# Regrouping the sampling hats by tap column and loading only the source columns each group can reach

A Trainium2 kernel in raw Bass, reviewed for correctness before it was run.

## The reference

~~~python
import numpy as np
import jax
import jax.numpy as jnp
def _softmax(x, axis=-1):
    return jax.nn.softmax(x, axis=axis)
def _gelu(x):
    return jax.nn.gelu(x, approximate=True)
def _silu(x):
    return jax.nn.silu(x)
def _sigmoid(x):
    return jax.nn.sigmoid(x)
def _layernorm(x, axis=-1, eps=1e-05):
    m = jnp.mean(x, axis=axis, keepdims=True)
    v = jnp.var(x, axis=axis, keepdims=True)
    return (x - m) / jnp.sqrt(v + eps)
def _scatter_add(tgt, idx, src, axis=0):
    return tgt.at[idx].add(src)
def _segment_sum(src, seg, n):
    return jax.ops.segment_sum(src, seg, n)
kernel_name = 'mk_conv_preact_d2_conv_nchw256_r2_dc9fe8'
def setup_inputs(seed: int=0):
    np.random.seed(seed)
    _w = jnp.asarray
    def _rec_inputs():
        import jax
        import jax.numpy as jnp
        _gk = jax.random.key(seed)
        x = -0.000125 + 0.9999 * jax.random.normal(jax.random.fold_in(_gk, 1), (2, 128, 128, 128), jnp.float32)
        return x
    x = _rec_inputs()
    def _L0_conv_setup():
        import jax, jax.numpy as jnp
        import numpy as np
        B, N, D = (2, 128, 128)
        key = jax.random.key(seed)
        ks = jax.random.split(key, 9)
        s = 1.0 / np.sqrt(D)
        return {'pair_repr': jax.random.normal(ks[0], (B, N, N, D), dtype=jnp.float32), 'Wa': jax.random.uniform(ks[1], (D, D), jnp.float32, -s, s), 'ba': jax.random.uniform(ks[2], (D,), jnp.float32, -s, s), 'Wb': jax.random.uniform(ks[3], (D, D), jnp.float32, -s, s), 'bb': jax.random.uniform(ks[4], (D,), jnp.float32, -s, s), 'Wg': jax.random.uniform(ks[5], (D, D), jnp.float32, -s, s), 'bg': jax.random.uniform(ks[6], (D,), jnp.float32, -s, s), 'Wo': jax.random.uniform(ks[7], (D, D), jnp.float32, -s, s), 'bo': jax.random.uniform(ks[8], (D,), jnp.float32, -s, s)}
    _L0_conv_all = _L0_conv_setup()
    _L0_conv_in = {k: v for k, v in _L0_conv_all.items() if k in ('Wa', 'ba', 'Wb', 'bb', 'Wg', 'bg', 'Wo', 'bo')}
    del _L0_conv_all
    def _L1_conv_setup():
        import jax, jax.numpy as jnp
        import numpy as np
        B, C, O, H, W = (8, 128, 128, 32, 32)
        K = 3
        def _bilinear_gather(x, py, px):
            Bb, Cc, Hh, Ww = x.shape
            y0f = jnp.floor(py)
            x0f = jnp.floor(px)
            wy = (py - y0f).reshape(Bb, 1, -1)
            wx = (px - x0f).reshape(Bb, 1, -1)
            y0 = y0f.astype(jnp.int32)
            x0 = x0f.astype(jnp.int32)
            flat = x.reshape(Bb, Cc, Hh * Ww)
            def gather(yi, xi):
                valid = (yi >= 0) & (yi < Hh) & (xi >= 0) & (xi < Ww)
                yc = jnp.clip(yi, 0, Hh - 1)
                xc = jnp.clip(xi, 0, Ww - 1)
                idx = (yc * Ww + xc).reshape(Bb, 1, -1)
                g = jnp.take_along_axis(flat, jnp.broadcast_to(idx, (Bb, Cc, idx.shape[-1])), axis=2)
                return g * valid.reshape(Bb, 1, -1).astype(x.dtype)
            v00 = gather(y0, x0)
            v01 = gather(y0, x0 + 1)
            v10 = gather(y0 + 1, x0)
            v11 = gather(y0 + 1, x0 + 1)
            return v00 * (1 - wy) * (1 - wx) + v01 * (1 - wy) * wx + v10 * wy * (1 - wx) + v11 * wy * wx
        key = jax.random.key(seed)
        k1, k2, k3 = jax.random.split(key, 3)
        x = jax.random.normal(k1, (B, C, H, W), dtype=jnp.float32)
        w_off = jax.random.normal(k2, (2 * K * K, C, K, K), dtype=jnp.float32) * 0.01
        b_off = jnp.zeros((2 * K * K,), dtype=jnp.float32)
        bound = float(np.sqrt(6.0 / (C * K * K + O * K * K)))
        w_def = jax.random.uniform(k3, (O, C, K, K), dtype=jnp.float32, minval=-bound, maxval=bound)
        return {'x': x, 'w_off': w_off, 'b_off': b_off, 'w_def': w_def}
    _L1_conv_all = _L1_conv_setup()
    _L1_conv_in = {k: v for k, v in _L1_conv_all.items() if k in ('w_off', 'b_off', 'w_def')}
    del _L1_conv_all
    return {'x': x, 'L0_conv_Wa': _L0_conv_in['Wa'], 'L0_conv_ba': _L0_conv_in['ba'], 'L0_conv_Wb': _L0_conv_in['Wb'], 'L0_conv_bb': _L0_conv_in['bb'], 'L0_conv_Wg': _L0_conv_in['Wg'], 'L0_conv_bg': _L0_conv_in['bg'], 'L0_conv_Wo': _L0_conv_in['Wo'], 'L0_conv_bo': _L0_conv_in['bo'], 'L1_conv_w_off': _L1_conv_in['w_off'], 'L1_conv_b_off': _L1_conv_in['b_off'], 'L1_conv_w_def': _L1_conv_in['w_def']}
def reference(x, L0_conv_Wa, L0_conv_ba, L0_conv_Wb, L0_conv_bb, L0_conv_Wg, L0_conv_bg, L0_conv_Wo, L0_conv_bo, L1_conv_w_off, L1_conv_b_off, L1_conv_w_def):
    import jax
    import jax.numpy as jnp
    def _L0_conv_ref(pair_repr, Wa, ba, Wb, bb, Wg, bg, Wo, bo):
        import jax, jax.numpy as jnp
        import numpy as np
        B, N, D = (2, 128, 128)
        a = pair_repr @ Wa + ba
        b = pair_repr @ Wb + bb
        g = jax.nn.sigmoid(pair_repr @ Wg + bg)
        ab = jnp.einsum('bijk,bikl->bijl', a, b)
        return g * ab @ Wo + bo
    def _L1_conv_ref(x, w_off, b_off, w_def):
        import jax, jax.numpy as jnp
        import numpy as np
        B, C, O, H, W = (8, 128, 128, 32, 32)
        K = 3
        def _bilinear_gather(x, py, px):
            Bb, Cc, Hh, Ww = x.shape
            y0f = jnp.floor(py)
            x0f = jnp.floor(px)
            wy = (py - y0f).reshape(Bb, 1, -1)
            wx = (px - x0f).reshape(Bb, 1, -1)
            y0 = y0f.astype(jnp.int32)
            x0 = x0f.astype(jnp.int32)
            flat = x.reshape(Bb, Cc, Hh * Ww)
            def gather(yi, xi):
                valid = (yi >= 0) & (yi < Hh) & (xi >= 0) & (xi < Ww)
                yc = jnp.clip(yi, 0, Hh - 1)
                xc = jnp.clip(xi, 0, Ww - 1)
                idx = (yc * Ww + xc).reshape(Bb, 1, -1)
                g = jnp.take_along_axis(flat, jnp.broadcast_to(idx, (Bb, Cc, idx.shape[-1])), axis=2)
                return g * valid.reshape(Bb, 1, -1).astype(x.dtype)
            v00 = gather(y0, x0)
            v01 = gather(y0, x0 + 1)
            v10 = gather(y0 + 1, x0)
            v11 = gather(y0 + 1, x0 + 1)
            return v00 * (1 - wy) * (1 - wx) + v01 * (1 - wy) * wx + v10 * wy * (1 - wx) + v11 * wy * wx
        x = jax.nn.relu(x)
        offset = jax.lax.conv_general_dilated(x, w_off, (1, 1), ((1, 1), (1, 1)), dimension_numbers=('NCHW', 'OIHW', 'NCHW')) + b_off[None, :, None, None]
        Bb, Cc, Hh, Ww = x.shape
        Ho, Wo = (offset.shape[2], offset.shape[3])
        K2 = K * K
        off = offset.reshape(Bb, K2, 2, Ho, Wo)
        ky, kx = jnp.meshgrid(jnp.arange(K), jnp.arange(K), indexing='ij')
        ky = ky.reshape(-1).astype(x.dtype)
        kx = kx.reshape(-1).astype(x.dtype)
        base_y = jnp.arange(Ho, dtype=x.dtype)[None, :, None] - 1.0 + ky[:, None, None]
        base_x = jnp.arange(Wo, dtype=x.dtype)[None, None, :] - 1.0 + kx[:, None, None]
        py = base_y + off[:, :, 0]
        px = base_x + off[:, :, 1]
        samp = _bilinear_gather(x, py, px).reshape(Bb, Cc, K2, Ho, Wo)
        out = jnp.einsum('bckhw,ock->bohw', samp, w_def.reshape(w_def.shape[0], Cc, K2))
        return out
    def _gn(v, G=32, eps=1e-05):
        B_, C_, H_, W_ = v.shape
        g = v.reshape(B_, G, C_ // G, H_, W_)
        m = jnp.mean(g, axis=(2, 3, 4), keepdims=True)
        s = jnp.var(g, axis=(2, 3, 4), keepdims=True)
        return ((g - m) / jnp.sqrt(s + eps)).reshape(v.shape)
    def _ln_c(v, eps=1e-06):
        m = jnp.mean(v, axis=1, keepdims=True)
        s = jnp.var(v, axis=1, keepdims=True)
        return (v - m) / jnp.sqrt(s + eps)
    def _ln_t(v, eps=1e-05):
        m = jnp.mean(v, axis=-1, keepdims=True)
        s = jnp.var(v, axis=-1, keepdims=True)
        return (v - m) / jnp.sqrt(s + eps)
    def _to_tokens(v):
        B_, C_, H_, W_ = v.shape
        return v.reshape(B_, C_, H_ * W_).transpose(0, 2, 1)
    def _from_tokens(t, like):
        B_, C_, H_, W_ = like.shape
        return t.transpose(0, 2, 1).reshape(B_, C_, H_, W_)
    x = x + _L0_conv_ref(_gn(x), L0_conv_Wa, L0_conv_ba, L0_conv_Wb, L0_conv_bb, L0_conv_Wg, L0_conv_bg, L0_conv_Wo, L0_conv_bo)
    x = x + _L1_conv_ref(_gn(x), L1_conv_w_off, L1_conv_b_off, L1_conv_w_def)
    return x
_drawn_inputs = setup_inputs
def setup_inputs(seed=0):
    import zlib
    import numpy as np
    out = dict(_drawn_inputs(seed))
    spreads = {'L1_conv_b_off': (0.0, 0.1)}
    factors = {'L0_conv_bg': 3.142}
    for name, (base, spread) in spreads.items():
        noise = np.random.default_rng([zlib.crc32(name.encode()), seed]).standard_normal(out[name].shape)
        drawn = base * np.exp(spread * noise) if base else spread * noise
        out[name] = jnp.asarray(drawn.astype(out[name].dtype))
    for name, factor in factors.items():
        out[name] = (out[name] * factor).astype(out[name].dtype)
    return out
~~~

## The kernel before

This version passed the check below.

Parts that the change does not touch are left out, as marked.

~~~python
from contextlib import ExitStack
import concourse.bass as bass
from concourse import mybir
IMGS, CH, HH, WW = 2, 128, 128, 128
P = 128
GC = 4
GROUPS = IMGS * CH // GC
GPI = CH // GC
FG = GC * WW
TAPS, NOFF = 9, 18
REACH = 2
MARGIN = REACH + 1
BR, WC = 4, 6
BPI = HH // BR
BANDS = IMGS * BPI
WINDOWS = -(-WW // WC)
LASTC = WW - (WINDOWS - 1) * WC
SRC_R, SRC_C = BR + 2 * MARGIN, WC + 2 * MARGIN
WPIX = SRC_R * SRC_C
PADR = HH + 2 * MARGIN
PADC = (WINDOWS - 1) * WC + SRC_C
BW = BR * WW
PAIRS = WINDOWS // 2
TGROUPS = -(-WINDOWS // 4)
BELOW_ALL = -1e30
EPS = 1e-5
TINY = 1e-30
ALU = mybir.AluOpType
ACT = mybir.ActivationFunctionType
AX = mybir.AxisListType
F32 = mybir.dt.float32
BF16 = mybir.dt.bfloat16
F16 = mybir.dt.float16
I32 = mybir.dt.int32
PART0, PART1, PART2, CONE = 0, 32, 64, 96
CROWS = 4
Y_ROWS, X_ROWS = SRC_R * TAPS, SRC_C * TAPS
RAW_AT = 96
CONST_AT = RAW_AT + NOFF
SUM_ROWS = CONST_AT + 3
TROWS = 3
CHUNK = TROWS * BW
IN_OFF = 16 * 3
IN_SELECT, SELECT_STEPS = 16 * 9, 8
BAND_STEPS, ROW_STEPS = 12, 2 + 4 * TAPS
ABG_STEPS = 11
W_STEPS = 16
FINAL_STEPS = 14
KROWS = CONE + CROWS
AXIS_ROWS = 32
OWN = 3 * TAPS
PIXEL_SCALE, WEIGHT_TOP = 128.0, 8192.0
DEF, OFF = 0, 1
# ... lines 54 to 66 left out
def preact_conv_kernel(nc, x, Wa, ba, Wb, bb, Wg, bg, Wo, bo, w_off, b_off, w_def,
                       ident_d, group_mask_d, select_d, select_all_d, coords_d, out):
    with ExitStack() as ctx:
        def sb(name, shape, dt=F32):
            return ctx.enter_context(nc.sbuf_tensor(name, shape, dt))
        def sem(name):
            return ctx.enter_context(nc.semaphore(name))
        x1_pad = nc.dram_tensor("x1_pad", [IMGS, CH, PADR, PADC], F32, kind="Internal").ap()
        hat_rows = [nc.dram_tensor("hat_y", [2, TROWS, SRC_R, CHUNK], F32, kind="Internal").ap(),
                    nc.dram_tensor("hat_x", [2, TROWS, SRC_C, CHUNK], F32, kind="Internal").ap()]
        pairs = [ctx.enter_context(nc.psum_tensor(f"pair{i}", [P, 2, 512], F32)) for i in range(2)]
        bank = [pairs[0][:, 0], pairs[0][:, 1], pairs[1][:, 0], pairs[1][:, 1]]
        bank += [ctx.enter_context(nc.psum_tensor(f"bank{i}", [P, 512], F32))[:]
                 for i in range(4, 8)]
        XR, BATCH = 8, 4
# ... lines 82 to 109 left out
        XA = 6
        weights = sb("weights", [P, 2, TAPS, BW])
        xg = (weights[:, 1].rearrange("p k c -> p (k c)")[:, 0:XR * FG]
              .rearrange("p (s c) -> p s c", s=XR))
        st6 = sb("st6", [P, XR, 6])
# ... lines 115 to 117 left out
        dev, dev2, vare, rstd, nbias = (sb(n, [P, BR2, BATCH])
                                        for n in ("dev", "dev2", "vare", "rstd", "nbias"))
        z = sb("z", [P, 2, PADC, SRC_R])
        xT, aT, gT, bm, gated = (z[:].rearrange("p s w r -> p (s w r)")[:, i * FG:(i + 1) * FG]
                                 for i in range(5))
        x_bo = sb("x_bo", [P, 2, FG])
        hy_all, hx_all = (sb(n, [P, TAPS, BW]) for n in ("hy_all", "hx_all"))
        hy_flat, hx_flat = (t[:].rearrange("p k c -> p (k c)") for t in (hy_all, hx_all))
        x1g = (hy_flat[:, 0:BATCH * GC * PADC]
               .rearrange("p (s f w) -> p s f w", s=BATCH, f=GC))
        pad_rows = hx_flat[:, 0:MARGIN * PADC]
        s6 = sb("s6", [P, BATCH, 6])
        mv1 = sb("mv1", [P, BR2, BATCH, 2])
# ... lines 131 to 134 left out
        vare2 = sb("vare2", [P, GROUPS])
        picked = sb("picked", [P, 2, IMGS, GPI])
        stats_c = sb("stats_c", [P, 2, IMGS])
        norm_c = sb("norm_c", [P, 2, IMGS])
        norm_band = sb("norm_band", [P, 2, IMGS, BPI])
        raw = sb("raw", [P, 2, SRC_R * PADC])
        z_hi, z_lo = (sb(n, [P, WW + 2, BR + 2], F16) for n in ("z_hi", "z_lo"))
        offs4 = sb("offs4", [P, BW])
        farthest = sb("farthest", [P, BANDS])
        dist = sb("dist", [P, 2, BW])
        hats = sb("hats", [P, 2, BW])
        w_work = [weights[:, 0].rearrange("p k c -> p (k c)")[:, 0:TAPS * P],
                  weights[:, 0].rearrange("p k c -> p (k c)")[:, TAPS * P:TAPS * (P + NOFF)]]
        w_flat = [w_defs[:].rearrange("p k c -> p (k c)"),
                  w_offs[:].rearrange("p k c -> p (k c)")]
        w_split = [w_work[0].rearrange("p (k c) -> p k c", k=TAPS),
                   w_work[1].rearrange("p (k c) -> p k c", k=TAPS)]
        w_his, w_los = ([both[0][:], both[1][:, :, 0:NOFF]]
                        for both in ((w_hi, woff_hi), (w_lo, woff_lo)))
        zT = sb("zT", [WPIX, 2, WINDOWS, P])
        samples_hi, samples_lo = (sb(n, [P, 2, TAPS, BW], F16)
                                  for n in ("samples_hi", "samples_lo"))
        res = x_bo
        y = sb("y", [P, 2, BW])
        select_all = sb("select_all", [P, NOFF, P], BF16)
        far_band = sb("far_band", [BANDS, 1])
        far_any = sb("far_any", [1, 1])
# ... lines 162 to 167 left out
        parts = sb("parts", [P, BW], BF16)
        offs, rest = hy_all[0:NOFF, 0], hy_all[0:NOFF, 1]
        row_in, row_z, row_zT = (hy_all[:, 2, i * P:(i + 1) * P] for i in range(3))
        far_dist, far_hats, far_weights = hx_all[:, 0:2], hx_all[:, 2:4], weights[:, 1, 0]
        samples = weights[:, 0]
        in_f32 = sem("in_f32")
        in_off = sem("in_off")
# ... lines 175 to 182 left out
        pad_set = sem("pad_set")
        pad_out = sem("pad_out")
        bn_done = sem("bn_done")
        mv_ready = sem("mv_ready")
# ... lines 187 to 202 left out
        g_done = sem("g_done")
        aT_ready = sem("aT_ready")
        bm_ready = sem("bm_ready")
        gT_ready = sem("gT_ready")
        ab_done = sem("ab_done")
        gated_ready = sem("gated_ready")
        o_done = sem("o_done")
        xbo_ready = sem("xbo_ready")
        x1_ready = sem("x1_ready")
        bn2_done = sem("bn2_done")
        mv1_ready = sem("mv1_ready")
        mv2_ready = sem("mv2_ready")
        final = sem("final")
        raw_in = [sem(f"raw_in{s}") for s in range(2)]
        res_in = [sem(f"res_in{s}") for s in range(2)]
        z_ready = sem("z_ready")
        z_hi_ready = sem("z_hi_ready")
        z_lo_ready = sem("z_lo_ready")
        off_done = sem("off_done")
        off_evicted = sem("off_evicted")
        located = sem("located")
        dist_ready = sem("dist_ready")
        reached = sem("reached")
        hat_out = [sem(f"hat_out{s}") for s in range(2)]
        hat_in = [sem(f"hat_in{g}") for g in range(TROWS)]
        hats_ready = sem("hats_ready")
        weights_ready = sem("weights_ready")
        z_turned = sem("z_turned")
        zT_a = sem("zT_a")
        zT_v = sem("zT_v")
        sampled = sem("sampled")
        samples_ready = sem("samples_ready")
        lows_ready = sem("lows_ready")
        scaling = sem("scaling")
        conv_done = sem("conv_done")
        y_ready = sem("y_ready")
        y_out = [sem(f"y_out{s}") for s in range(2)]
        far_step = sem("far_step")
        flags_ready = sem("flags_ready")
        waits_taken = sem("waits_taken")
        band_row_set = sem("band_row_set")
        g_raw_in, g_row_in, g_res_in, g_y_out = (sem(f"g_{n}") for n in ("raw_in", "row_in",
                                                                         "res_in", "y_out"))
        g_off_done, g_row_turned, g_coord_done, g_sampled, g_conv_done = (
            sem(f"g_{n}") for n in ("off_done", "row_turned", "coord_done", "sampled", "conv_done"))
        g_step, g_z_ready, g_coords_ready, g_row_ready, g_zT_ready = (
            sem(f"g_{n}") for n in ("step", "z_ready", "coords_ready", "row_ready", "zT_ready"))
        g_weights_ready, g_added, g_y_ready = (
            sem(f"g_{n}") for n in ("weights_ready", "added", "y_ready"))
        def after_wait(eng):
            eng.sem_inc(waits_taken, 1)
        def general(eng, band, per_band, at_start=None, before_image=None, before_band=None):
            eng.wait_ge(flags_ready, 2)
            needed = eng.value_load(any_flag[:], min_val=0, max_val=1)
            with eng.If(needed != 0):
                if at_start:
                    at_start()
                with eng.Fori(0, IMGS) as img:
                    if before_image:
                        before_image()
# ... lines 263 to 282 left out
        B_T, B_A, B_B, B_G, B_AB, B_O, B_ST, B_W = range(8)
        B_OFF, B_CONV, B_ZT, B_S = 2, 3, (4, 5), (6, 7)
# ... lines 285 to 289 left out
        def sampled_pair(b):
            return bank[B_S[b]][:, 0:TAPS * 2 * WC * BR].rearrange("p (k c) -> p k c", k=TAPS)
        ORDER = [(step[0], int(step[1:])) for step in (
            "k0 O0 s0 s1 Q0 k1 s2 T0 k2 s3 H0 T1 T2 k3 s4 T3 s5 T4 k4 T5 c0 s6 c1 z0 k5 s7 "
# ... lines 294 to 308 left out
        def _(sp):
# ... lines 310 to 315 left out
            for g in range(BATCH):
                load_x(g, g)
            for dst, src in ((w_abg[:, 0], Wa), (w_abg[:, 1], Wb), (w_abg[:, 2], Wg), (w_o[:], Wo),
                             (bias_a[:], ba.rearrange("(p a) -> p a", a=1)),
                             (bias_g[:], bg.rearrange("(p a) -> p a", a=1)),
                             (row_b[:], bb.rearrange("(a p) -> a p", a=1)),
                             (row_o[:], bo.rearrange("(a p) -> a p", a=1)),
                             (ident[:], ident_d), (group_mask[:], group_mask_d)):
                sp.dma_start(dst, src).then_inc(in_f32, 16)
            for g in range(BATCH, XR):
                load_x(g, g)
            sp.dma_start(w_offs[:], w_off).then_inc(in_off, 16)
            sp.wait_ge(const_set, 7)
            sp.dma_start(bias_off[0:NOFF, :],
                         b_off.rearrange("(p a) -> p a", a=1)).then_inc(in_off, 16)
            sp.dma_start(parts[CONE:KROWS, :], coords_d).then_inc(in_off, 16)
            sp.dma_start(w_defs[:], w_def).then_inc(in_def, 16)
            sp.dma_start(select_all[:], select_all_d).then_inc(in_def, 16)
            sp.wait_ge(select_set, 2)
            sp.dma_start(ramps[CONST_AT:SUM_ROWS, :], coords_d[0:3]).then_inc(in_select, 16)
            for axis, size in enumerate((SRC_R, SRC_C)):
                used = size * TAPS
                sp.dma_start(chosen[CONST_AT + 1 + axis:CONST_AT + 2 + axis, axis, 0:used],
                             coords_d[0:1, 0:used]).then_inc(in_select, 16)
                for g in range(TROWS):
                    at = g * TROWS * size
                    sp.dma_start(
                        chosen[CONST_AT:CONST_AT + 1, axis, at:at + TROWS * size]
                        .rearrange("p (o k) -> p o k", k=TROWS),
                        select_d[axis * AXIS_ROWS + OWN:axis * AXIS_ROWS + OWN + 1,
                                 g * TROWS:(g + 1) * TROWS, :]
                        .rearrange("p k (c r) -> p c r k", r=SRC_R)
                        [:, 0:(1, SRC_C)[axis], 0:(SRC_R, 1)[axis], :]
                        .rearrange("p c r k -> p (c r) k"),
                        allow_slow_non_contiguous=True).then_inc(in_select, 16)
            sp.wait_ge(pad_set, 1)
            for b in range(IMGS):
                for r in (0, PADR - MARGIN):
                    sp.dma_start(x1_pad[b, :, r:r + MARGIN, :].rearrange("c r w -> c (r w)"),
                                 pad_rows).then_inc(pad_out, 16)
            def store_x1(g, s):
                wait(sp, x1_ready, g + 1)
                sp.dma_start(x1_groups[bass.ds(g, 1), MARGIN:MARGIN + HH]
                             .rearrange("g r f w -> (g r) f w"),
                             x1g[:, s % BATCH]).then_inc(x1_out[s % BATCH], 16)
            def group(g, s):
                if isinstance(g, int) and g == 5:
                    sp.wait_ge(select_set, SELECT_STEPS - 1)
                    sp.dma_start(chosen[RAW_AT:RAW_AT + NOFF], chosen[0:NOFF]
                                 ).then_inc(in_select, 16)
                if not isinstance(g, int) or g + XR < GROUPS:
                    load_x(g + XR, s)
                if not isinstance(g, int) or g > 0:
                    store_x1(g - 1, (s - 1) % XR)
            over(sp, XR, XR, GROUPS, XR, group)
            store_x1(GROUPS - 1, (GROUPS - 1) % XR)
            for s in range(BATCH):
                sp.wait_ge(x1_out[s], 16 * GROUPS // BATCH)
            sp.wait_ge(pad_out, 16 * 2 * IMGS)
            def load_raw(n, s):
                wait(sp, z_ready, n - 1)
                sp.dma_start(raw[:, s, :],
                             x1_pad[bass.ds(n // BPI, 1), :, bass.ds(n % BPI * BR, SRC_R), :]
                             .rearrange("b c r w -> (b c) (r w)")).then_inc(raw_in[s], 16)
            def load_res(n, s):
                wait(sp, y_ready, n - 1)
                sp.dma_start(res[:, s, :].rearrange("p (r w) -> p r w", r=BR),
                             x1_pad[bass.ds(n // BPI, 1), :, bass.ds(n % BPI * BR + MARGIN, BR),
                                    MARGIN:MARGIN + WW]
                             .rearrange("b c r w -> (b c) r w")).then_inc(res_in[s], 16)
            def store_y(n, s):
                wait(sp, y_ready, n + 1)
                sp.dma_start(out_v[bass.ds(n // BPI, 1), :, bass.ds(n % BPI * BW, BW)]
                             .rearrange("b c q -> (b c) q"), y[:, s, :]).then_inc(y_out[s], 16)
            def spread_hats(n, s):
                sp.wait_ge(hat_out[s], landed(n, s, 32))
                for g in range(TROWS):
                    wait(sp, weights_ready, TAPS * (n - 1) + TROWS * (g + 1))
                    rows = [hat_rows[0][s, g].rearrange("(o r) c -> o r c", o=1),
                            hat_rows[1][s, g].rearrange("(r o) c -> r o c", o=1)]
                    for dst, src in zip((hy_flat, hx_flat), rows):
                        sp.dma_start(dst[0:WPIX, g * CHUNK:(g + 1) * CHUNK],
                                     src.broadcast_to([SRC_C, SRC_R, CHUNK])
                                     ).then_inc(hat_in[g], 16)
            load_raw(0, 0)
            load_raw(1, 1)
            load_raw(2, 0)
            spread_hats(0, 0)
            load_raw(3, 1)
            spread_hats(1, 1)
            def band(n, s):
                known = isinstance(n, int)
                if not known or n + 4 < BANDS:
                    load_raw(n + 4, s)
                if not known or n >= 2:
                    store_y(n - 2, s)
                if not known or n < BANDS:
                    load_res(n, s)
                if not known or n + 2 < BANDS:
                    spread_hats(n + 2, s)
            over(sp, 2, 6, BANDS + 2, 2, band)
            for s in range(2):
                sp.wait_ge(y_out[s], 16 * BANDS // 2)
            def far_band_io(img, b, n):
                sp.dma_start(raw[:, 0, :], x1_pad[bass.ds(img, 1), :, bass.ds(b * BR, SRC_R), :]
                             .rearrange("b c r w -> (b c) (r w)")).then_inc(g_raw_in, 16)
                sp.dma_start(res[:, 0, :].rearrange("p (r w) -> p r w", r=BR),
                             x1_pad[bass.ds(img, 1), :, bass.ds(b * BR + MARGIN, BR),
                                    MARGIN:MARGIN + WW]
                             .rearrange("b c r w -> (b c) r w")).then_inc(g_res_in, 16)
                with sp.Fori(0, HH) as h:
                    sp.wait_ge(g_row_ready, n * HH + h + 1)
                    sp.dma_start(row_in, x1_pad[bass.ds(img, 1), :, bass.ds(h + MARGIN, 1),
                                                   MARGIN:MARGIN + WW]
# ... lines 430 to 438 left out
        def _(pe):
# ... lines 440 to 555 left out
            def locate(n, u, _):
                pe.wait_ge(off_evicted, n + 1)
                wait(pe, dist_ready, n)
                for axis in range(2):
                    mm = nc.tensor.matmul(pairs[0][:, axis, :], select[:, axis, :],
                                          offs4[0:SUM_ROWS, :], start=True, stop=True)
                mm.then_inc(located, 1)
            def sample(n, u, p):
# ... lines 564 to 570 left out
                for w in (2 * p, 2 * p + 1):
                    cols = min(WC, WW - w * WC)
                    at = (w % 2) * BR * WC
                    mm = nc.tensor.matmul(
                        sampled_pair(b)[:, :, at:at + BR * cols],
                        zT[:, u, w, :],
                        weights[0:WPIX, u, :, w * WC * BR:(w * WC + cols) * BR],
                        start=True, stop=True)
                mm.then_inc(sampled, 1)
            def turn_windows(n, u, g):
# ... lines 581 to 589 left out
                for w in ws:
                    mm = nc.tensor.transpose(
                        bank[B_ZT[g % 2]][0:WPIX, (w % 4) * P:(w % 4 + 1) * P],
                        z[:, u, w * WC:w * WC + SRC_C, :].rearrange("p w r -> p (w r)"),
                        ident[:])
                mm.then_inc(z_turned, 1)
# ... lines 596 to 640 left out
            def far_band_products(img, b, n):
# ... lines 642 to 645 left out
                with pe.Fori(0, HH) as h:
# ... lines 647 to 650 left out
                    for k in range(TAPS):
                        for d in range(2):
                            mm = nc.tensor.matmul(pairs[0][:, d, :],
                                                  select_all[0:KROWS, 2 * k + d, :],
                                                  parts[0:KROWS, :], start=True, stop=True)
                        mm.then_inc(g_coord_done, 1)
# ... lines 657 to 672 left out
        def _(act):
# ... lines 674 to 706 left out
            def make_z(n, u, half):
# ... lines 708 to 712 left out
                done = nc.scalar.activation(
                    z[:, u, columns], raw[:, u, :].rearrange("p (r w) -> p w r", r=SRC_R)[:, columns],
                    ACT.Relu,
                    bias=norm_band[:, 1].rearrange("p b n -> p (b n)")[:, bass.ds(n, 1)],
# ... lines 717 to 737 left out
            def store_hats(n, u, _):
                wait(act, hats_ready, n + 1)
                for axis, rows in enumerate((Y_ROWS, X_ROWS)):
                    act.dma_start(hat_rows[axis][u].rearrange("g r (k c) -> (g r k) c", k=TROWS),
                                  hats[0:rows, axis, :]).then_inc(hat_out[u], 16)
            def copy_samples(n, u, p):
                b = (PAIRS * u + p) % 2
                wait(act, sampled, PAIRS * n + p + 1)
                if p == 0:
                    wait(act, conv_done, n - 1)
                c0, c1 = 2 * p * WC * BR, min(2 * (p + 1) * WC * BR, BW)
                nc.scalar.activation(samples_hi[:, u, :, c0:c1], sampled_pair(b)[:, :, 0:c1 - c0],
                                     ACT.Copy, scale=PIXEL_SCALE).then_inc(samples_ready, 1)
            def copy_windows(n, u, g):
# ... lines 752 to 757 left out
                nc.scalar.copy(zT[:, u, 4 * g:4 * g + c, :].rearrange("p w c -> p (w c)"),
                               bank[B_ZT[0]][0:WPIX, 0:c * P]).then_inc(zT_a, 1)
            def prologue():
                act.wait_ge(select_set, SELECT_STEPS)
# ... lines 762 to 780 left out
        def _(dve):
# ... lines 782 to 861 left out
                dve.wait_ge(abg, 9)
                nc.vector.tensor_copy(w_abg_hi[:], w_abg_work[:]).then_inc(abg, 1)
                dve.wait_ge(abg, 10)
                nc.vector.tensor_tensor(w_abg_lo[:], w_abg_work[:], w_abg_hi[:],
                                        ALU.subtract).then_inc(abg, 1)
            def scale_weights(g):
                if g == 2:
                    dve.wait_ge(in_def, 32)
                    dve.wait_ge(in_off, IN_OFF)
                    for j in (DEF, OFF):
                        nc.vector.scalar_tensor_tensor(
                            out=w_work[j], in0=w_flat[j], scalar=-1.0, in1=w_flat[j],
                            op0=ALU.mult, op1=ALU.max).then_inc(scaling, 1)
                elif g == 3:
                    dve.wait_ge(scaling, 2)
                    for j in (DEF, OFF):
                        nc.vector.tensor_reduce(w_most[:, j:j + 1], w_work[j], AX.X,
                                                ALU.max).then_inc(scaling, 1)
                elif g == 4:
                    dve.wait_ge(select_set, 2)
                    for axis, size in enumerate((SRC_R, SRC_C)):
                        for t in range(TROWS):
                            at = t * TROWS * size
                            ins = nc.vector.tensor_copy(
                                chosen[0:RAW_AT, axis, at:at + TROWS * size]
                                .rearrange("p (o k) -> p o k", k=TROWS),
                                select_all[0:RAW_AT, 2 * t * TROWS:2 * (t + 1) * TROWS, 0:size]
                                .rearrange("p (k d) o -> p d o k", d=2)[:, axis])
                        ins.then_inc(select_set, 1)
                    for q in range(0, RAW_AT, 32):
                        nc.vector.tensor_copy(chosen[q:q + 32, 0, RAW_AT:RAW_AT + NOFF],
                                              ident[q:q + 32, q:q + NOFF]).then_inc(select_set, 1)
                elif g == 5:
                    dve.wait_ge(scaling, 5)
                    nc.vector.tensor_reduce(
                        w_top[:], bank[B_W][0:1, 0:2 * P].rearrange("p (j c) -> p j c", j=2),
                        AX.X, ALU.max).then_inc(scaling, 1)
                elif g == 6:
                    dve.wait_ge(in_select, IN_SELECT + 16)
                    nc.vector.tensor_copy(select[:], chosen[0:SUM_ROWS])
                    nc.vector.tensor_copy(offs4[RAW_AT:SUM_ROWS, :],
                                          ramps[RAW_AT:SUM_ROWS, :]).then_inc(select_set, 1)
                elif g == 7:
                    dve.wait_ge(scaling, 7)
                    nc.vector.tensor_scalar(w_top_all[:], bank[B_W][:, 0:2], TINY, None,
                                            ALU.max).then_inc(scaling, 1)
            for g in range(XA):
                row_stats(g, g)
                dve.wait_ge(bn_done, g + 1)
                row_means(g, g)
                if g == BATCH - 1:
                    deviations(0, 0)
                    variance(0, 0)
                    norm_bias(0, 0)
# ... lines 916 to 933 left out
            def group(g, s):
# ... lines 935 to 943 left out
                nc.vector.scalar_tensor_tensor(
                    out=bm[:].rearrange("p (f l) -> p f l", f=GC),
                    in0=bank[B_B].rearrange("p (f l) -> p f l", f=GC),
                    scalar=abg_unscale[:, 1:2],
                    in1=all_b[:].rearrange("p (f l) -> p f l", f=1).broadcast_to([P, GC, P]),
                    op0=ALU.mult, op1=ALU.add).then_inc(bm_ready, 1)
                if ahead:
# ... lines 951 to 988 left out
            dve.wait_ge(final, 3)
            nc.vector.tensor_tensor(devs2[:], devs[:], devs[:], ALU.mult).then_inc(final, 1)
            dve.wait_ge(final, 5)
            nc.vector.scalar_tensor_tensor(
                out=vare2[:], in0=bank[B_ST][:, 2 * GROUPS:3 * GROUPS], scalar=EPS,
                in1=mg2[:, :, 1], op0=ALU.add, op1=ALU.add).then_inc(final, 1)
            dve.wait_ge(final, 6)
            for j, per_group in enumerate((vare2[:], mg2[:, :, 0])):
                nc.vector.tensor_tensor(
                    picked[:, j], per_group.rearrange("p (b g) -> p b g", b=IMGS),
                    group_mask[:].rearrange("p (b g) -> p b g", b=1)
                    .broadcast_to([P, IMGS, GPI]), ALU.mult).then_inc(final, 1)
            dve.wait_ge(final, 8)
            for j in range(2):
                nc.vector.tensor_reduce(stats_c[:, j, :], picked[:, j], AX.X,
                                        ALU.add).then_inc(final, 1)
            dve.wait_ge(final, 11)
            nc.vector.scalar_tensor_tensor(
                out=norm_c[:, 1, :], in0=stats_c[:, 1, :], scalar=-1.0, in1=norm_c[:, 0, :],
                op0=ALU.mult, op1=ALU.mult).then_inc(final, 1)
            dve.wait_ge(final, 12)
            for j in range(2):
                nc.vector.tensor_copy(
                    norm_band[:, j],
                    norm_c[:, j, :].rearrange("p (b n) -> p b n", n=1)
                    .broadcast_to([P, IMGS, BPI])).then_inc(final, 1)
            def make_hats(n, u, _):
                dve.wait_ge(dist_ready, n + 1)
                if not isinstance(n, int) or n > 0:
                    dve.wait_ge(hat_out[1 - u], landed(n - 1, 1 - u, 32))
                nc.vector.tensor_scalar(hats[:], dist[:], -1.0, 0.0, ALU.add,
                                        ALU.min).then_inc(hats_ready, 1)
                nc.vector.tensor_reduce(farthest[RAW_AT:CONST_AT, bass.ds(n, 1)],
                                        dist[RAW_AT:CONST_AT, 0, :], AX.X,
                                        ALU.max).then_inc(reached, 1)
            def copy_samples_lo(n, u, p):
                b = (PAIRS * u + p) % 2
                wait(dve, samples_ready, PAIRS * n + p + 1)
                if p == 0:
                    wait(dve, conv_done, n - 1)
                c0, c1 = 2 * p * WC * BR, min(2 * (p + 1) * WC * BR, BW)
                nc.vector.scalar_tensor_tensor(
                    out=samples_lo[:, u, :, c0:c1], in0=sampled_pair(b)[:, :, 0:c1 - c0],
                    scalar=PIXEL_SCALE, in1=samples_hi[:, u, :, c0:c1],
                    op0=ALU.mult, op1=ALU.subtract).then_inc(lows_ready, 1)
            def split_z(n, u, _):
                dve.wait_ge(z_hi_ready, n + 1)
                nc.vector.scalar_tensor_tensor(
                    out=z_lo[:], in0=z[:, u, MARGIN - 1:MARGIN + 1 + WW,
                                       MARGIN - 1:MARGIN + 1 + BR],
                    scalar=PIXEL_SCALE, in1=z_hi[:], op0=ALU.mult,
                    op1=ALU.subtract).then_inc(z_lo_ready, 1)
            def copy_windows(n, u, g):
# ... lines 1042 to 1047 left out
                nc.vector.tensor_copy(zT[:, u, 4 * g:4 * g + c, :].rearrange("p w c -> p (w c)"),
                                      bank[B_ZT[1]][0:WPIX, 0:c * P]).then_inc(zT_v, 1)
            def add_x1(n, u, k):
                if k < TAPS - 1:
# ... lines 1052 to 1085 left out
            nc.vector.tensor_reduce(far_any[:], bank[B_OFF][0:1, 0:BANDS], AX.X,
                                    ALU.max).then_inc(far_step, 1)
            nc.vector.tensor_scalar(flags[:], bank[B_OFF][0:1, 0:BANDS], float(REACH),
                                    None, ALU.is_gt).then_inc(flags_ready, 1)
            dve.wait_ge(far_step, 5)
            nc.vector.tensor_scalar(any_flag[:], far_any[:], float(REACH), None,
                                    ALU.is_gt).then_inc(flags_ready, 1)
            def free_row():
# ... lines 1094 to 1102 left out
            def far_band_weights(img, b, n):
# ... lines 1104 to 1113 left out
                nc.vector.tensor_scalar(
                    z[:, 0], raw[:, 0, :].rearrange("p (r w) -> p w r", r=SRC_R), 0.0, None,
                    ALU.max).then_inc(g_z_ready, 1)
                dve.wait_ge(g_off_done, n + 1)
# ... lines 1118 to 1172 left out
            general(dve, far_band_weights,
# ... lines 1174 to 1176 left out
                    free_row, first_row, next_row)
        @block.gpsimd
        def _(pool):
            pool.wait_ge(const_set, 3)
            def inverse_root(c, s):
                pool.wait_ge(vare_ready, c + 1)
                nc.gpsimd.tensor_tensor(rstd[:, s], vare[:, s], minus_half[:, 0:BATCH],
                                        ALU.pow).then_inc(rstd_ready, 1)
            inverse_root(0, 0)
            pool.wait_ge(rows_copied, 1)
            pool.wait_ge(const_set, 7)
            pool.wait_ge(abg, 6)
            nc.gpsimd.tensor_tensor(abg_scale[:], abg_top_all[:], minus_one[:],
                                    ALU.pow).then_inc(abg, 1)
            def low_x(g):
                wait(pool, xT_hi_ready, g + 1)
                nc.gpsimd.tensor_tensor(xT_lo[:], xT[:], xT_hi[:],
                                        ALU.subtract).then_inc(xT_lo_ready, 1)
            low_x(0)
            def group(g, s):
# ... lines 1197 to 1202 left out
                wait(pool, x1_ready, g - 1)
                nc.gpsimd.tensor_tensor(
                    x_bo[:, s % 2, :].rearrange("p (f w) -> p f w", f=GC),
                    xg[:, s, :].rearrange("p (f w) -> p f w", f=GC),
                    all_o[:].rearrange("p (f l) -> p f l", f=1).broadcast_to([P, GC, P]),
                    ALU.add).then_inc(xbo_ready, 1)
                if batch_ahead(g, s):
                    inverse_root(*batch_ahead(g, s))
                step = g - (GROUPS - XR) if isinstance(g, int) else None
                if step == 0:
                    pool.wait_ge(scaling, 8)
                    nc.gpsimd.tensor_tensor(w_scale[:], w_top_all[:], minus_one[:, 0:2],
                                            ALU.pow).then_inc(scaling, 1)
                elif step == 1:
                    pool.wait_ge(scaling, 9)
                    for j in (DEF, OFF):
                        nc.gpsimd.tensor_scalar(
                            w_work[j], w_flat[j], w_scale[:, j:j + 1], WEIGHT_TOP,
                            ALU.mult, ALU.mult).then_inc(scaling, 1)
                elif step == 2:
                    pool.wait_ge(scaling, 11)
                    for j in (DEF, OFF):
                        nc.gpsimd.tensor_copy(w_his[j], w_split[j]).then_inc(scaling, 1)
                elif step == 3:
                    pool.wait_ge(scaling, 13)
                    for j in (DEF, OFF):
                        nc.gpsimd.tensor_tensor(w_los[j], w_split[j], w_his[j],
                                                ALU.subtract).then_inc(scaling, 1)
                    nc.gpsimd.tensor_scalar(
                        unscale[:], w_top_all[:], 1 / (PIXEL_SCALE * WEIGHT_TOP), None,
                        ALU.mult).then_inc(scaling, 1)
            over(pool, XR, XR, GROUPS, XR, group)
            pool.wait_ge(final, 10)
            nc.gpsimd.tensor_tensor(norm_c[:, 0, :], stats_c[:, 0, :], minus_half[:, 0:IMGS],
                                    ALU.pow).then_inc(final, 1)
            def weigh(n, u, k):
                if k % TROWS == 0:
                    pool.wait_ge(hat_in[k // TROWS], 32 * n + 32)
                if k == 0:
                    wait(pool, sampled, PAIRS * (n - 1))
                nc.gpsimd.tensor_tensor(weights[0:WPIX, u, k, :], hy_all[0:WPIX, k, :],
                                        hx_all[0:WPIX, k, :], ALU.mult).then_inc(weights_ready, 1)
            def prologue():
                for k in range(TAPS):
                    weigh(0, 0, k)
            bands(pool, {"k": weigh}, prologue)
def kernel(x, L0_conv_Wa, L0_conv_ba, L0_conv_Wb, L0_conv_bb, L0_conv_Wg, L0_conv_bg, L0_conv_Wo,
           L0_conv_bo, L1_conv_w_off, L1_conv_b_off, L1_conv_w_def):
    import ml_dtypes
    import numpy as np
    import concourse.bacc as bacc
    from concourse.bass_utils import run_bass_kernel_spmd
    chan = np.arange(CH)
    group_mask = (chan[:, None] // GC == np.arange(GPI)[None]).astype(np.float32)
    select = np.zeros((2 * AXIS_ROWS, TAPS, WPIX), np.float32)
    select_all = np.zeros((P, NOFF, P), np.float32)
    q = np.arange(WPIX)
    for k in range(TAPS):
        for d in range(2):
            j = 2 * k + d
            for p, part in enumerate((PART0, PART1, PART2)):
                select[d * AXIS_ROWS + p * TAPS + k, k] = 1
                select_all[part + j, j] = 1
            shift = (k // 3, k % 3)[d]
            own = (q % SRC_R, q // SRC_R)[d]
            select[d * AXIS_ROWS + OWN, k] = REACH + shift - own
            select[d * AXIS_ROWS + OWN + 1, k] = 1
            select_all[CONE, j] = (0, -1)[d] + shift - (0, 1)[d] * np.arange(P)
            select_all[CONE + (1, 3)[d], j] = 1
    w, r = np.divmod(np.arange(BW), BR)
    coords = np.stack([np.ones(BW), r, w % WC, w]).astype(ml_dtypes.bfloat16)
    arrays = {
        "x": x, "Wa": L0_conv_Wa, "ba": L0_conv_ba, "Wb": L0_conv_Wb, "bb": L0_conv_bb,
# ... lines 1276 to 1280 left out
        "select": select.astype(ml_dtypes.bfloat16),
        "select_all": select_all.astype(ml_dtypes.bfloat16), "coords": coords,
    }
    arrays = {f"in_{n}": np.ascontiguousarray(a) for n, a in arrays.items()}
    nc = bacc.Bacc("TRN2", target_bir_lowering=False, num_devices=1)
    args = [nc.dram_tensor(n, a.shape, mybir.dt.from_np(a.dtype), kind="ExternalInput").ap()
            for n, a in arrays.items()]
    out = nc.dram_tensor("out", (IMGS, CH, HH, WW), F32, kind="ExternalOutput").ap()
# ... lines 1289 to 1291 left out
~~~

## The change

The bilinear hat rows are regrouped so that each of the three groups holds the taps that share one horizontal shift. With offsets bounded by `REACH`, such a group can touch only `NEAR_C` = 10 of a window's 12 source columns, so each spread DMA fills 100 partitions instead of 120. `hx_flat` is cleared once before the band loop, so columns outside a group's reach get weight zero. The weight product writes each result back to its original tap slot, which leaves the sampling matmuls and the convolution as they were.

~~~diff
--- before.py
+++ after.py
@@ -15,8 +15,9 @@
 BANDS = IMGS * BPI
 WINDOWS = -(-WW // WC)
 LASTC = WW - (WINDOWS - 1) * WC
 SRC_R, SRC_C = BR + 2 * MARGIN, WC + 2 * MARGIN
+NEAR_C = WC + 2 * REACH
 WPIX = SRC_R * SRC_C
 PADR = HH + 2 * MARGIN
 PADC = (WINDOWS - 1) * WC + SRC_C
 BW = BR * WW
@@ -225,8 +226,9 @@
         reached = sem("reached")
         hat_out = [sem(f"hat_out{s}") for s in range(2)]
         hat_in = [sem(f"hat_in{g}") for g in range(TROWS)]
         hats_ready = sem("hats_ready")
+        hx_cleared = sem("hx_cleared")
         weights_ready = sem("weights_ready")
         z_turned = sem("z_turned")
         zT_a = sem("zT_a")
         zT_v = sem("zT_v")
@@ -341,12 +343,11 @@
                     at = g * TROWS * size
                     sp.dma_start(
                         chosen[CONST_AT:CONST_AT + 1, axis, at:at + TROWS * size]
                         .rearrange("p (o k) -> p o k", k=TROWS),
-                        select_d[axis * AXIS_ROWS + OWN:axis * AXIS_ROWS + OWN + 1,
-                                 g * TROWS:(g + 1) * TROWS, :]
-                        .rearrange("p k (c r) -> p c r k", r=SRC_R)
-                        [:, 0:(1, SRC_C)[axis], 0:(SRC_R, 1)[axis], :]
+                        select_d[axis * AXIS_ROWS + OWN:axis * AXIS_ROWS + OWN + 1]
+                        .rearrange("p (k g) (c r) -> p g c r k", g=TROWS, r=SRC_R)
+                        [:, g, 0:(1, SRC_C)[axis], 0:(SRC_R, 1)[axis], :]
                         .rearrange("p c r k -> p (c r) k"),
                         allow_slow_non_contiguous=True).then_inc(in_select, 16)
             sp.wait_ge(pad_set, 1)
             for b in range(IMGS):
@@ -391,16 +392,18 @@
                 sp.wait_ge(hat_out[s], landed(n, s, 32))
                 for g in range(TROWS):
                     wait(sp, weights_ready, TAPS * (n - 1) + TROWS * (g + 1))
                     rows = [hat_rows[0][s, g].rearrange("(o r) c -> o r c", o=1),
-                            hat_rows[1][s, g].rearrange("(r o) c -> r o c", o=1)]
+                            hat_rows[1][s, g, g:g + NEAR_C].rearrange("(r o) c -> r o c", o=1)]
                     for dst, src in zip((hy_flat, hx_flat), rows):
-                        sp.dma_start(dst[0:WPIX, g * CHUNK:(g + 1) * CHUNK],
-                                     src.broadcast_to([SRC_C, SRC_R, CHUNK])
+                        sp.dma_start(dst[g * SRC_R:(g + NEAR_C) * SRC_R,
+                                         g * CHUNK:(g + 1) * CHUNK],
+                                     src.broadcast_to([NEAR_C, SRC_R, CHUNK])
                                      ).then_inc(hat_in[g], 16)
             load_raw(0, 0)
             load_raw(1, 1)
             load_raw(2, 0)
+            sp.wait_ge(hx_cleared, 1)
             spread_hats(0, 0)
             load_raw(3, 1)
             spread_hats(1, 1)
             def band(n, s):
@@ -884,10 +887,10 @@
                             at = t * TROWS * size
                             ins = nc.vector.tensor_copy(
                                 chosen[0:RAW_AT, axis, at:at + TROWS * size]
                                 .rearrange("p (o k) -> p o k", k=TROWS),
-                                select_all[0:RAW_AT, 2 * t * TROWS:2 * (t + 1) * TROWS, 0:size]
-                                .rearrange("p (k d) o -> p d o k", d=2)[:, axis])
+                                select_all[0:RAW_AT, :, 0:size]
+                                .rearrange("p (k g d) o -> p g d o k", g=TROWS, d=2)[:, t, axis])
                         ins.then_inc(select_set, 1)
                     for q in range(0, RAW_AT, 32):
                         nc.vector.tensor_copy(chosen[q:q + 32, 0, RAW_AT:RAW_AT + NOFF],
                                               ident[q:q + 32, q:q + NOFF]).then_inc(select_set, 1)
@@ -1011,8 +1014,10 @@
                 nc.vector.tensor_copy(
                     norm_band[:, j],
                     norm_c[:, j, :].rearrange("p (b n) -> p b n", n=1)
                     .broadcast_to([P, IMGS, BPI])).then_inc(final, 1)
+            dve.wait_ge(pad_out, 16 * 2 * IMGS)
+            nc.vector.memset(hx_flat, 0.0).then_inc(hx_cleared, 1)
             def make_hats(n, u, _):
                 dve.wait_ge(dist_ready, n + 1)
                 if not isinstance(n, int) or n > 0:
                     dve.wait_ge(hat_out[1 - u], landed(n - 1, 1 - u, 32))
@@ -1239,9 +1244,10 @@
                 if k % TROWS == 0:
                     pool.wait_ge(hat_in[k // TROWS], 32 * n + 32)
                 if k == 0:
                     wait(pool, sampled, PAIRS * (n - 1))
-                nc.gpsimd.tensor_tensor(weights[0:WPIX, u, k, :], hy_all[0:WPIX, k, :],
+                tap = k % TROWS * TROWS + k // TROWS
+                nc.gpsimd.tensor_tensor(weights[0:WPIX, u, tap, :], hy_all[0:WPIX, k, :],
                                         hx_all[0:WPIX, k, :], ALU.mult).then_inc(weights_ready, 1)
             def prologue():
                 for k in range(TAPS):
                     weigh(0, 0, k)
~~~

## The check

The check is the build for the chip, then a run in the instruction-level simulator with its race detector on. The run must end, and the outputs must be finite and agree with the reference within bounds. The ways it can end:

A. it passes
B. a data race: two accesses to the same memory (SBUF, PSUM or DRAM) that nothing orders, a PSUM bank conflict among them
C. a semaphore race: a wait that different increments can meet, or an increment or clear that is not ordered with a wait and can change what the wait sees
D. deadlock or hang: instructions wait on each other for ever, whether the build finds the cycle, the simulator stops, or the run times out
E. NaN or inf turns up in an output or on the way
F. wrong values: finite, but they differ from the reference by more than the check allows
G. a read of memory that was never written or still holds another tile's data, or an access out of bounds
H. the build refuses the kernel: no space, an operand or instruction that the hardware rules do not allow, or a check of the builder such as low-precision accumulation
I. the chip stops the program with an error

## The review, before the run

**Geometry.** `SRC_R` = 10, `SRC_C` = 12, `WPIX` = 120, `NEAR_C` = 10, `CHUNK` = 1536. The horizontal position is `w % 6 + 2 + kx + off`. With |off| ≤ 2 it lies in [kx, kx + 9], so columns `g:g+NEAR_C` with g = kx suffice, and g = 2 ends exactly at 12. Larger offsets raise the flag and take the general path.

**Tap order.** Both sources of `chosen` now use tap = 3k + g: `"p (k g) (c r) -> p g c r k"` and `"p (k g d) o -> p g d o k"`. `weigh` inverts this with `tap = k % TROWS * TROWS + k // TROWS`. Input `hy_all[:, k]` still belongs to chunk k // 3. Safe.

**Shapes.** The destination has 100 partitions and the source is [10, 10, 1536] after the broadcast, the same form as 120 against [12, 10, 1536]. Safe.

**Counts.** `hat_in[g]` still gets two DMAs, 32 per band. `weights_ready` still gets nine per band in k order, so `TAPS * (n - 1) + TROWS * (g + 1)` still frees chunk g. Safe.

**The clear.** Four DMAs read `pad_rows`, giving 64, and DVE waits `16 * 2 * IMGS` = 64 before the memset. SP waits `hx_cleared` before the first spread. Pool is ordered behind both through `hat_in`. No cycle: the pad DMAs go out early, and `load_raw(2, 0)` needs only the first `z_ready`. Safe.

**Slot reuse.** The `weights[:, 0]` and `weights[:, 1]` aliases are retired before the bands. Permuting the tap order inside a slot does not alter the gates on the slot. Safe.

**hy outside the near rows: least trust.** The same narrowed destination applies to both tensors: `for dst, src in zip((hy_flat, hx_flat), rows)` writes partitions `g * SRC_R:(g + NEAR_C) * SRC_R`. The Pool product still reads all of `hy_all[0:WPIX, k, :]`. The partitions that no DMA fills are:
- g = 0: 100..119 of columns 0..1535.
- g = 1: 0..9 and 110..119 of columns 1536..3071.
- g = 2: 0..19 of columns 3072..4607.

Only `hx_flat` is cleared. The visible earlier writer of hy is `x1g`, which covers `BATCH * GC * PADC` = 4·4·138 = 2208 columns of 4608. Chunk 0 and hy index 3 therefore hold finite old data, which a zero hx cancels.

Index 4 beyond column 2207 and index 5 have no visible writer on partitions 0..9 and 110..119. Indices 6, 7 and 8 have none on partitions 0..19. The other hy views (`offs`, `rest`, `row_in` and its neighbours) lie in indices 0 to 2, and the visible uses of `row_in` are in the general path. Before the change every one of the 120 partitions was loaded for each chunk, so this gap did not exist.

Never-written SBUF reads as NaN in the simulator, and NaN times zero is NaN. The first reach is k = 4 of band 0, in Pool's prologue. Those weights are then the moving operand of a 120-row contraction, `weights[0:WPIX, u, ...]`. NaN would spread to every channel of the affected taps' samples, and through the convolution to the output. Clearing hx does not help when the other factor is not finite.

The version survives only if omitted code initialises those bytes of `hy_flat`. The margins of `x1g` presumably must be zeroed somewhere, but that needs only its own 2208 columns. Clearing `hy_flat` too, or keeping the hy load at 120 partitions, would close the gap.

**Numerics otherwise.** The dropped columns had hat value zero up to rounding, so a finite run would match.

The same defect could be reported as an uninitialised read rather than as NaN. The NaN fill makes the latter likelier.

Chances: A 19%, B 3%, C 1%, D 2%, E 50%, F 3%, G 20%, H 2%, I 0%.

Forecast: E.

## The result

The version read memory that it had not written, or went out of bounds.

~~~text
RuntimeError: Attempt to read data for sbuf tensor hy_all (id: 57) accessed memory that's partially uninitialized
~~~

## The repair

A later version passed the same check. Against the failing version:

~~~diff
--- before.py
+++ after.py
@@ -221,19 +221,19 @@
         z_lo_ready = sem("z_lo_ready")
         off_done = sem("off_done")
         off_evicted = sem("off_evicted")
         located = sem("located")
         dist_ready = sem("dist_ready")
         reached = sem("reached")
         hat_out = [sem(f"hat_out{s}") for s in range(2)]
         hat_in = [sem(f"hat_in{g}") for g in range(TROWS)]
         hats_ready = sem("hats_ready")
-        hx_cleared = sem("hx_cleared")
+        hats_cleared = sem("hats_cleared")
         weights_ready = sem("weights_ready")
         z_turned = sem("z_turned")
         zT_a = sem("zT_a")
         zT_v = sem("zT_v")
         sampled = sem("sampled")
         samples_ready = sem("samples_ready")
         lows_ready = sem("lows_ready")
         scaling = sem("scaling")
         conv_done = sem("conv_done")
@@ -396,19 +396,19 @@
                             hat_rows[1][s, g, g:g + NEAR_C].rearrange("(r o) c -> r o c", o=1)]
                     for dst, src in zip((hy_flat, hx_flat), rows):
                         sp.dma_start(dst[g * SRC_R:(g + NEAR_C) * SRC_R,
                                          g * CHUNK:(g + 1) * CHUNK],
                                      src.broadcast_to([NEAR_C, SRC_R, CHUNK])
                                      ).then_inc(hat_in[g], 16)
             load_raw(0, 0)
             load_raw(1, 1)
             load_raw(2, 0)
-            sp.wait_ge(hx_cleared, 1)
+            sp.wait_ge(hats_cleared, 2)
             spread_hats(0, 0)
             load_raw(3, 1)
             spread_hats(1, 1)
             def band(n, s):
                 known = isinstance(n, int)
                 if not known or n + 4 < BANDS:
                     load_raw(n + 4, s)
                 if not known or n >= 2:
                     store_y(n - 2, s)
@@ -1010,19 +1010,22 @@
                 out=norm_c[:, 1, :], in0=stats_c[:, 1, :], scalar=-1.0, in1=norm_c[:, 0, :],
                 op0=ALU.mult, op1=ALU.mult).then_inc(final, 1)
             dve.wait_ge(final, 12)
             for j in range(2):
                 nc.vector.tensor_copy(
                     norm_band[:, j],
                     norm_c[:, j, :].rearrange("p (b n) -> p b n", n=1)
                     .broadcast_to([P, IMGS, BPI])).then_inc(final, 1)
             dve.wait_ge(pad_out, 16 * 2 * IMGS)
-            nc.vector.memset(hx_flat, 0.0).then_inc(hx_cleared, 1)
+            nc.vector.memset(hx_flat, 0.0).then_inc(hats_cleared, 1)
+            for r in range(BATCH):
+                dve.wait_ge(x1_out[r], 16 * GROUPS // BATCH)
+            nc.vector.memset(hy_flat, 0.0).then_inc(hats_cleared, 1)
             def make_hats(n, u, _):
                 dve.wait_ge(dist_ready, n + 1)
                 if not isinstance(n, int) or n > 0:
                     dve.wait_ge(hat_out[1 - u], landed(n - 1, 1 - u, 32))
                 nc.vector.tensor_scalar(hats[:], dist[:], -1.0, 0.0, ALU.add,
                                         ALU.min).then_inc(hats_ready, 1)
                 nc.vector.tensor_reduce(farthest[RAW_AT:CONST_AT, bass.ds(n, 1)],
                                         dist[RAW_AT:CONST_AT, 0, :], AX.X,
                                         ALU.max).then_inc(reached, 1)
~~~

## Why

**The fault.** The change narrows the destination of the spread DMA once, and the loop applies it to both hat tensors. In `for dst, src in zip((hy_flat, hx_flat), rows)` the destination is `dst[g * SRC_R:(g + NEAR_C) * SRC_R, ...]`. With `SRC_R` = 10 and `NEAR_C` = 10, that is 100 partitions: 0..99, 10..109 and 20..119 for g = 0, 1, 2. Before the change it was `dst[0:WPIX, ...]`, all 120.

The reader did not narrow. Pool still multiplies `hy_all[0:WPIX, k, :]` by `hx_all[0:WPIX, k, :]`. The change fills the gap in one factor only, with `nc.vector.memset(hx_flat, 0.0)`. The tool message names the other factor, `hy_all`.

**Where the bytes are missing.** Tap index k covers columns 512k to 512k + 511 of `hy_flat`. The earlier tenant `x1g` covers `BATCH * GC * PADC` = 4·4·138 = 2208 columns. All of them had been written, because `store_x1` sends whole slots to DRAM and the previous version passed. Indices 0 to 3 end at column 2047, so in band 0 their unfilled partitions hold old but written data.

Index 4 covers columns 2048 to 2559. On partitions 0..9 and 110..119, its columns 2208 to 2559 have no visible writer. Index 5 has the same gap over its whole width. Indices 6 to 8 lack partitions 0..19.

Pool's prologue runs `weigh(0, 0, k)` for k = 0 to 8. By this count the first bad read is k = 4 of band 0. The message does not name the instruction, so that trip is a deduction. "Partially uninitialized" fits an operand in which 100 partitions were loaded and 20 were not.

**Not an ordering fault.** Before k = 3 Pool waits for `hat_in[1]` to reach 32, so both DMAs of that chunk have landed. No longer wait would help, since nothing was ever going to write those partitions.

**The repair.** The line that removes the fault is `nc.vector.memset(hy_flat, 0.0).then_inc(hats_cleared, 1)`. It gives every unfilled byte of hy the value zero, so the product there is zero times zero. Each band's DMAs write the same partitions of a chunk, so the zeros stay for all bands.

`sp.wait_ge(hats_cleared, 2)` goes with it. It holds the first spread until both memsets are done, so neither can wipe loaded hats.

The loop of `dve.wait_ge(x1_out[r], 16 * GROUPS // BATCH)` does not bear on the uninitialised read. Each wait is for 16·64/4 = 256. The new memset needs it because `x1g` lies in `hy_flat`, and stores of x1 may still be reading it. Changing `hx_cleared` to `hats_cleared` is otherwise only a rename.

This cures the fault rather than silencing the check, because the weights of the unreachable columns become defined zeros. The tap regrouping and `NEAR_C` are untouched and passed with the repair, so neither had to be undone; the narrowing by `NEAR_C` needed the clear of hy beside it.

**Not settled.** No run shows whether, without the read check, the NaN would have reached the output. Loading hy on all 120 partitions should also close the gap; not run.

## On a chip

On a chip the 20 unfilled partitions would hold whatever bytes lay there, and a finite value times the cleared hx is zero, so the result would be right wherever those bytes are finite. Bytes that happen to decode as NaN or infinity would give NaN weights and spoil the taps that the matmul sums over those rows. This rests on the code and on floating-point arithmetic; nothing shown says what SBUF holds when a kernel starts.

## The review in hindsight

The review found the cause. The deciding step was to compare writer and reader partition by partition: the `zip` loop narrows both tensors, Pool still reads `hy_all[0:WPIX, k, :]`, and "Only `hx_flat` is cleared." It then counted how far the earlier tenant reaches, 2208 of 4608 columns, and so found bytes with no visible writer. It also named both cures: clearing `hy_flat`, which the repair does, and keeping the hy load at 120 partitions.

It chose the wrong letter. It wrote: "The same defect could be reported as an uninitialised read rather than as NaN. The NaN fill makes the latter likelier." That step took the NaN to be seen only after the product. The run stopped when an instruction read the unwritten bytes, which comes before any product of those bytes exists. Since the run ends at its first failure, the read belonged ahead of the value computed from it. G had 20% against 50% for E.

One smaller point was right only in that the margins had to be written, and was given without its ground. The review said the margins of `x1g` "must be zeroed somewhere". `store_x1` reads whole slots, and the earlier version passed, so all 2208 columns were written; the margins hold `BELOW_ALL`, not zero.

## What to carry to other kernels

When a load is narrowed to part of a buffer, list every operand whose load shrank and check that each reader shrank too or that the rest of each operand is initialised. Zeroing one factor of a product does not excuse the other: it is still read, and the simulator here stopped at that read. Old data from an aliased tenant covers only the columns the tenant had, so count them. A clear added to such a buffer must also wait until the old tenant's stores are done.
